# Router top-k threshold search moved to two passes over 16-bit integer keys, with a shorter lag in the output-projection/logits pipeline

A Trainium2 kernel in raw Bass, reviewed for correctness before it was run.

## The reference

~~~python
import numpy as np
import jax
import jax.numpy as jnp
def _softmax(x, axis=-1):
    return jax.nn.softmax(x, axis=axis)
def _gelu(x):
    return jax.nn.gelu(x, approximate=True)
def _silu(x):
    return jax.nn.silu(x)
def _sigmoid(x):
    return jax.nn.sigmoid(x)
def _layernorm(x, axis=-1, eps=1e-05):
    m = jnp.mean(x, axis=axis, keepdims=True)
    v = jnp.var(x, axis=axis, keepdims=True)
    return (x - m) / jnp.sqrt(v + eps)
def _scatter_add(tgt, idx, src, axis=0):
    return tgt.at[idx].add(src)
def _segment_sum(src, seg, n):
    return jax.ops.segment_sum(src, seg, n)
kernel_name = 'mk_xattn_ffn_d1_seqx_r4_236a9b'
def setup_inputs(seed: int=0):
    np.random.seed(seed)
    _w = jnp.asarray
    def _rec_inputs():
        import jax
        import jax.numpy as jnp
        _rk = jax.random.key(seed)
        x = -0.0002928 + 1 * jax.random.normal(jax.random.fold_in(_rk, 1), (2, 1024, 256), jnp.float32)
        _lenS = 1024 - jax.random.randint(jax.random.fold_in(_rk, 7), (2,), 0, max(1, 1024 // 4) + 1, jnp.int32)
        _lenS2 = 154 - jax.random.randint(jax.random.fold_in(_rk, 8), (2,), 0, max(1, 154 // 4) + 1, jnp.int32)
        _ctx_1024P = jax.random.normal(jax.random.fold_in(_rk, 11), (2, 16, 256), jnp.float32)
        _ctx_1024c = jax.random.dirichlet(jax.random.fold_in(_rk, 511), 0.3 * jnp.ones((16,), jnp.float32), (2, 154))
        _ctx_1024t = jnp.einsum('bsk,bkd->bsd', _ctx_1024c, _ctx_1024P)
        _ctx_1024t = _ctx_1024t * jax.lax.rsqrt(jnp.mean(jnp.square(_ctx_1024t)) + 1e-12) * 0.953939
        ctx_1024 = 0.000227908 + 0.99994 * (_ctx_1024t + 0.3 * jax.random.normal(jax.random.fold_in(_rk, 611), (2, 154, 256), jnp.float32))
        return (x, ctx_1024)
    x, ctx_1024 = _rec_inputs()
    def _L0_xattn_setup():
        import jax, jax.numpy as jnp
        import numpy as np
        HEADS = 16
        key = jax.random.key(seed)
        ks = jax.random.split(key, 6)
        b, n, m, dim = (2, 512, 128, 256)
        s = dim ** (-0.5)
        return {'x': jax.random.normal(ks[0], (b, n, dim), jnp.float32), 'mem': jax.random.normal(ks[1], (b, m, dim), jnp.float32), 'Wq': jax.random.normal(ks[2], (dim, dim), jnp.float32) * s, 'Wkv': jax.random.normal(ks[3], (dim, 2 * dim), jnp.float32) * s, 'Wout': jax.random.normal(ks[4], (dim, dim), jnp.float32) * s, 'bout': jnp.zeros((dim,), jnp.float32)}
    _L0_xattn_all = _L0_xattn_setup()
    _L0_xattn_in = {k: v for k, v in _L0_xattn_all.items() if k in ('Wq', 'Wkv', 'Wout', 'bout')}
    del _L0_xattn_all
    def _L0_ffn_setup():
        import jax, jax.numpy as jnp
        import numpy as np
        key = jax.random.key(seed)
        k0, k1, k2, k3 = jax.random.split(key, 4)
        B, S, D, F, E = (8, 512, 256, 512, 8)
        x = jax.random.normal(k0, (B, S, D), dtype=jnp.float32)
        Wg = jax.random.normal(k1, (D, E), dtype=jnp.float32) * 0.02
        W1 = jax.random.normal(k2, (E, D, F), dtype=jnp.float32) * 0.02
        W2 = jax.random.normal(k3, (E, F, D), dtype=jnp.float32) * 0.02
        return {'x': x, 'Wg': Wg, 'W1': W1, 'W2': W2}
    _L0_ffn_all = _L0_ffn_setup()
    _L0_ffn_in = {k: v for k, v in _L0_ffn_all.items() if k in ('Wg', 'W1', 'W2')}
    del _L0_ffn_all
    return {'x': x, 'ctx_1024': ctx_1024, 'L0_xattn_Wq': _L0_xattn_in['Wq'], 'L0_xattn_Wkv': _L0_xattn_in['Wkv'], 'L0_xattn_Wout': _L0_xattn_in['Wout'], 'L0_xattn_bout': _L0_xattn_in['bout'], 'L0_ffn_Wg': _L0_ffn_in['Wg'], 'L0_ffn_W1': _L0_ffn_in['W1'], 'L0_ffn_W2': _L0_ffn_in['W2']}
def reference(x, ctx_1024, L0_xattn_Wq, L0_xattn_Wkv, L0_xattn_Wout, L0_xattn_bout, L0_ffn_Wg, L0_ffn_W1, L0_ffn_W2):
    import jax
    import jax.numpy as jnp
    def _L0_xattn_ref(x, mem, Wq, Wkv, Wout, bout):
        import jax, jax.numpy as jnp
        import numpy as np
        HEADS = 16
        b, n, dim = x.shape
        h = HEADS
        d = dim // h
        scale = d ** (-0.5)
        mem_len = mem.shape[1]
        q = x @ Wq
        xc = jnp.concatenate((mem, x), axis=1)
        kv = xc @ Wkv
        k, v = jnp.split(kv, 2, axis=-1)
        def to_heads(t):
            bb, nn, _ = t.shape
            return t.reshape(bb, nn, h, d).transpose(0, 2, 1, 3)
        q, k, v = (to_heads(q), to_heads(k), to_heads(v))
        dots = jnp.einsum('bhid,bhjd->bhij', q, k) * scale
        j = dots.shape[-1]
        i_idx = jnp.arange(n)[:, None]
        j_idx = jnp.arange(j)[None, :]
        mask = j_idx > i_idx + mem_len
        dots = jnp.where(mask[None, None], -jnp.inf, dots)
        attn = jax.nn.softmax(dots, axis=-1)
        out = jnp.einsum('bhij,bhjd->bhid', attn, v)
        out = out.transpose(0, 2, 1, 3).reshape(b, n, dim)
        return out @ Wout + bout
    def _L0_ffn_ref(x, Wg, W1, W2):
        import jax, jax.numpy as jnp
        import numpy as np
        B, S, D = x.shape
        E = Wg.shape[1]
        T = B * S
        cap = max(1, T // E)
        xt = x.reshape(T, D)
        logits = xt @ Wg
        probs = jax.nn.softmax(logits, axis=-1)
        pT = probs.T
        _, top_idx = jax.lax.top_k(pT, cap)
        sel = jnp.zeros((E, T), dtype=bool).at[jnp.arange(E)[:, None], top_idx].set(True)
        masked = jnp.where(sel, pT, -jnp.inf)
        assigned = sel.any(axis=0)
        tok2exp = jnp.where(assigned, jnp.argmax(masked, axis=0), jnp.argmax(pT, axis=0))
        weights = jnp.take_along_axis(probs, tok2exp[:, None], axis=1)[:, 0]
        out = jnp.zeros_like(xt)
        for e in range(E):
            gate = jnp.where(tok2exp == e, weights, 0.0)
            h = jax.nn.gelu(xt @ W1[e], approximate=False) @ W2[e]
            out = out + gate[:, None] * h
        return out.reshape(B, S, D)
    x = x + _L0_xattn_ref(_layernorm(x, axis=-1), ctx_1024, L0_xattn_Wq, L0_xattn_Wkv, L0_xattn_Wout, L0_xattn_bout)
    x = x + _L0_ffn_ref(_layernorm(x, axis=-1), L0_ffn_Wg, L0_ffn_W1, L0_ffn_W2)
    return x
_drawn_inputs = setup_inputs
def setup_inputs(seed=0):
    import zlib
    import numpy as np
    out = dict(_drawn_inputs(seed))
    spreads = {'L0_xattn_bout': (0.0, 0.1)}
    factors = {'L0_ffn_Wg': 4.095, 'L0_ffn_W1': 3.907, 'L0_ffn_W2': 3.83}
    for name, (base, spread) in spreads.items():
        noise = np.random.default_rng([zlib.crc32(name.encode()), seed]).standard_normal(out[name].shape)
        drawn = base * np.exp(spread * noise) if base else spread * noise
        out[name] = jnp.asarray(drawn.astype(out[name].dtype))
    for name, factor in factors.items():
        out[name] = (out[name] * factor).astype(out[name].dtype)
    return out
~~~

## The kernel before

This version passed the check below.

Parts that the change does not touch are left out, as marked.

~~~python
from contextlib import ExitStack
import concourse.bass as bass
from concourse import mybir
F32 = mybir.dt.float32
BF16 = mybir.dt.bfloat16
I32 = mybir.dt.int32
U32 = mybir.dt.uint32
ALU = mybir.AluOpType
ACT = mybir.ActivationFunctionType
AX = mybir.AxisListType
P = 128
NB = 2
S = 1024
M = 154
D = 256
KT = D // P
H = 16
HD = D // H
NG = 4
GH = H // NG
J = M + S
JT = -(-J // P)
JP = JT * P
QT = S // P
T = NB * S
TT = T // P
E = 8
F = 512
FT = F // P
CAP = T // E
NS = (T + E * (P - 1)) // P + 1
SCALE = float(HD) ** -0.5
EPS = 1e-5
NPROD = 6
QPART = [0, 0, 1, 1, 0, 2]
KPART = [0, 1, 0, 1, 2, 0]
LAG = 8
NPIECES = 3
XW = 2 * D
RING = 4
NS = -(-NS // RING) * RING
NS_MOST = (T // P + E // 2) // RING * RING
NOWHERE = 1 << 20
KROWS = NPROD * HD
SROWS = KROWS + 2
VC = 32
SAFE = 40.0
NEG = -1.0e30
def first_query(t):
    return max(0, t * P - M)
STEP_TILES = [[0], [1], [2], [3, 8, 9], [4, 7], [5, 6]]
assert sorted(sum(STEP_TILES, [])) == list(range(JT))
STEPS = []
for _tiles in STEP_TILES:
    _col = first_query(_tiles[0]) if len(_tiles) == 1 else 0
    STEPS.append([])
    for _t in _tiles:
        STEPS[-1].append((_t, first_query(_t), _col))
        _col += S - first_query(_t)
    assert _col <= S
NSTEP = len(STEPS)
def max_pieces(qt):
    width, out = M + P * (qt + 1), []
    while width > 0:
        n = min(512, width)
        out.append((width - n, n))
        width -= n
    return out[::-1]
NPIECE = sum(len(max_pieces(qt)) for qt in range(QT))
# ... lines 70 to 76 left out
def halves(pieces):
    cut = min(range(1, len(pieces)), key=lambda i: abs(sum(p[2] - p[1] for p in pieces[:i]) - sum(p[2] - p[1] for p in pieces[i:])))
    return pieces[:cut], pieces[cut:]
VALUE_PIECES = [halves(sorted(((t, a, z, c0 - q0) for (t, q0, c0) in step for (a, z) in split_at_bank(q0, S)),
                              key=lambda p: -p[1])) for step in STEPS]
def xattn_ffn(nc, x, ctx, Wq, Wkv, Wout, bout, Wg, W1, W2, out, rows_d, qd, kd, force_shift=False):
    es = ExitStack()
    with es:
        def sb(name, shape, dt=F32):
            return es.enter_context(nc.sbuf_tensor(name, shape, dt))
        def sem(name):
            return es.enter_context(nc.semaphore(name))
# ... lines 89 to 92 left out
        VN = NB * JT * D
        v_all = wts[:, E * KT * F + E * FT * D - VN:].rearrange("p (b t n) -> p b t n", b=NB, t=JT)
        E_EARLY = (E * FT * D - VN) // (FT * D)
# ... lines 96 to 109 left out
        c0 += D
        icol = mid[:, c0:c0 + P].bitcast(I32)
        ic2 = mid[:, c0 + P:c0 + 2 * P].bitcast(I32)
        q_st = [sb(f"q_st{i}", [SROWS, GH, S], BF16) for i in range(2)]
        k_st = [sb(f"k_st{i}", [SROWS, GH, JP], BF16) for i in range(2)]
# ... lines 115 to 140 left out
        seen = sb("seen", [P, P])
        irow = sb("irow", [P, 1], I32)
        ir2 = sb("ir2", [P, 1], I32)
        fcol = sb("fcol", [P, P])
        frow = sb("frow", [P, 4])
# ... lines 146 to 151 left out
        bnd = sb("bnd", [P, 8])
        flag = sb("flag", [P, NB], I32)
        bmax = sb("bmax", [P, NB])
        ball = sb("ball", [P, NB])
        ps = es.enter_context(nc.psum_tensor("ps", [P, 4096], F32))
# ... lines 157 to 179 left out
        heads_made = sem("heads_made")
        dve_step = sem("dve_step")
        ve_done = sem("ve_done")
        sqrt_done = sem("sqrt_done")
# ... lines 184 to 224 left out
        pt_ready = sem("pt_ready")
        cnt_done = sem("cnt_done")
        tot_ready = sem("tot_ready")
        sel_done = sem("sel_done")
        selT_ready = sem("selT_ready")
        hot_done = sem("hot_done")
# ... lines 231 to 250 left out
        JOBS = jobs_of(0) + jobs_of(1)
        NBK = 7
        QK = [n for n, j in enumerate(JOBS) if j[0] in "qk"]
        TR = [n for n, j in enumerate(JOBS) if j[0] in "tc"]
        VJ = [n for n, j in enumerate(JOBS) if j[0] == "v"]
        PER_HALF = 5
        PER_B = PER_HALF * KT
        def stores(slot, n):
            return len([i for i in range(n) if i % NPIECES == slot])
        work_at = [0]
        def work(n):
# ... lines 262 to 274 left out
        xt2_sb = piece_f[:, 4 * D:6 * D].rearrange("p (a n) -> p a n", a=2)
        w1c_sb = [piece_f[:, i * KT * F:(i + 1) * KT * F] for i in range(2)]
        TE = TT * E
        route = [[v_st[i][:, :, :, :].rearrange("p t h c -> p (t h c)"), 0] for i in range(2)]
        def rwork(i, n):
            buf, at = route[i]
            route[i][1] += n
            assert route[i][1] <= JT * GH * VC
            return buf[:, at:at + n]
        r_probs = rwork(0, TE)
        r_max = rwork(0, TT)
        r_PT = rwork(0, P)
        r_junk = rwork(0, P)
        r_eq = rwork(0, P)
        r_sel = rwork(0, P)
        r_one = rwork(0, P)
        r_tmp = rwork(0, TE)
        r_hot = rwork(0, TE)
        r_te = rwork(1, TE)
        r_inc = rwork(1, TE)
        r_reset = rwork(1, TE)
        r_exp = rwork(1, NS)
        r_i128 = rwork(1, 16)
        r_e8 = rwork(1, E)
        r_nt = rwork(1, E)
        r_end = rwork(1, E)
        r_pos = rwork(1, TT)
        r_any = rwork(1, TT)
        r_gate = rwork(1, TT)
        r_tx = rwork(1, NS * E)
        r_ge = [rwork(1, P) for _ in range(2)]
        r_hotb = rwork(1, TE // 2).bitcast(BF16)
        r_posi = sb("r_posi", [P, 2, TT], I32)
        r_posf = sb("r_posf", [P, 2, TT])
        tok1 = sb("tok1", [P, TT])
        slot_tok = sb("slot_tok", [P, NS], U32)
        slot_gate = sb("slot_gate", [P, NS])
        nowhere = sb("nowhere", [P, NS])
        more = sb("more", [P, 1], I32)
        take_ix = [sb(f"take_ix{i}", [P, 1], U32) for i in range(RING)]
        give_ix = [sb(f"give_ix{i}", [P, 1], U32) for i in range(RING)]
        zero1 = sb("zero1", [P, 1], U32)
        r_texp = sb("r_texp", [P, NS], I32)
        ROUNDS = 15
        jint = sb("jint", [P, 4], I32)
        digit = sb("digit", [P, ROUNDS, 4], I32)
        cand = sb("cand", [P, 4], I32)
        mstep = sb("mstep", [P, 1], I32)
        ndig = sb("ndig", [P, 4])
        cnt_b = sb("cnt_b", [P, 4], BF16)
        lim = sb("lim", [P, 2])
        warm = sb("warm", [1, 1])
        rec = sb("rec", [P, 2, H])
        tok = sb("tok", [P, TT], I32)
        slot_no = sb("slot_no", [P, NS], I32)
        blk = es.enter_context(nc.Block())
        @blk.sync
        def _(sp):
            xr = x.rearrange("b (t p) d -> p (b t) d", p=P)
            n = TT // 4
            for i in range(4):
                sp.dma_start(xres[:, i * n:(i + 1) * n, :], xr[:, i * n:(i + 1) * n, :]).then_inc(x_in[i], 16)
                if i == 1:
                    sp.dma_start(wq_sb[:, :, :], Wq.rearrange("(k p) n -> p k n", p=P)).then_inc(w_in, 16)
                    sp.dma_start(wkv_sb[:, :, :], Wkv.rearrange("(k p) n -> p k n", p=P)).then_inc(w_in, 16)
            sp.dma_start(wout_sb[:, :, :], Wout.rearrange("(k p) n -> p k n", p=P)).then_inc(w2_small, 16)
            sp.dma_start(wg_sb[:, :, :], Wg.rearrange("(k p) n -> p k n", p=P)).then_inc(w2_small, 16)
            sp.dma_start(bias[:, :], bout.partition_broadcast(P)).then_inc(bias_in, 16)
            def store_pieces(i0, i1):
                for i in range(i0, i1):
                    kind, b, m, n0, w = JOBS[QK[i]]
                    sp.wait_ge(mid_done, i + 1)
                    sp.wait_ge(low_done, i + 1)
                    dst = (qd if kind == "q" else kd)[b, m, :, :, n0:n0 + w]
                    sp.dma_start(dst.rearrange("c p n -> p c n"), piece[:, i % NPIECES, :, 0:w]).then_inc(qk_out[i % NPIECES], 16)
            def stage(pa, b, m):
                for c in range(NPROD):
                    for st, src, part, w in ((q_st, qd, QPART, S), (k_st, kd, KPART, J)):
# ... lines 353 to 402 left out
        def _(pool):
# ... lines 404 to 410 left out
            nc.gpsimd.iota(irow[:, :], pattern=[[0, 1]], base=0, channel_multiplier=1).then_inc(iota_made, 1)
            nc.gpsimd.iota(jint[:, :], pattern=[[1, 4]], base=0, channel_multiplier=0).then_inc(iota_made, 1)
            nc.gpsimd.iota(tok[:, :], pattern=[[P, TT]], base=1, channel_multiplier=1).then_inc(iota_made, 1)
            nc.gpsimd.iota(slot_no[:, :], pattern=[[P, NS]], base=NOWHERE, channel_multiplier=1).then_inc(iota_made, 1)
# ... lines 415 to 435 left out
            pool.wait_ge(tri_made, 1)
            nc.gpsimd.affine_select(out=tri[:, :], in_=tri[:, :], compare_op=ALU.is_ge, fill=NEG,
                                    base=0, pattern=[[-1, P]], channel_multiplier=1).then_inc(tri_made, 1)
            nc.gpsimd.memset(zero1[:, :], 0).then_inc(tri_made, 1)
# ... lines 440 to 442 left out
            def load_v(pa, b, m):
                g = 2 * m + pa
                nc.gpsimd.tensor_copy(v_st[pa][:, :, :, 0:HD],
                                      v_all[:, bass.ds(b, 1), :, bass.ds(g * (GH * HD), GH * HD)]
                                      .rearrange("p b t (h c) -> p (b t) h c", h=GH)).then_inc(v_in, 1)
            for i in range(len(QK)):
                w = JOBS[QK[i]][4]
                if i == PER_B:
                    pool.wait_ge(bias_in, 16)
                    pool.wait_ge(xn_done, TT)
                    for t in range(TT):
                        nc.gpsimd.tensor_tensor(xres[:, t, :], xres[:, t, :], bias, ALU.add).then_inc(biased, 1)
                    pool.wait_ge(vcopy_done, len(VJ) // 2)
                    for pa in range(2):
                        load_v(pa, 0, 0)
# ... lines 458 to 462 left out
            over_partitions(1)
            pool.wait_ge(vcopy_done, len(VJ))
            with pool.Fori(0, NG - 1) as it:
                for pa in range(2):
# ... lines 467 to 471 left out
            def take(u, k, at):
                nc.gpsimd.tensor_tensor(take_ix[u][:, :], slot_tok[:, bass.ds(k, 1)], zero1[:, :], ALU.add).then_inc(took, 1)
                pool.wait_ge(took, at)
                pool.sem_inc(index_there, 1)
# ... lines 476 to 478 left out
            def give(u, k, at):
                pool.wait_ge(fy_done, k + 1 + 2)
                nc.gpsimd.tensor_tensor(give_ix[u][:, :], slot_tok[:, bass.ds(k, 1)], zero1[:, :], ALU.add).then_inc(took, 1)
                pool.wait_ge(took, at)
                pool.sem_inc(index_there, 1)
# ... lines 484 to 511 left out
        def _(act):
# ... lines 513 to 517 left out
            ntr = nqk = 0
            for jn, job in enumerate(JOBS):
                act.wait_ge(proj_ready, jn + 1)
                bk, b = bank(jn % NBK), job[1]
# ... lines 522 to 529 left out
                elif job[0] == "v":
                    nc.scalar.copy(v_all[:, b, job[2]:job[2] + 2, :], bk.rearrange("p (t n) -> p t n", t=2)).then_inc(vcopy_done, 1)
                else:
                    w, sl = job[4], nqk % NPIECES
                    if nqk >= NPIECES:
# ... lines 535 to 551 left out
            with act.Fori(0, NG) as it:
                for pa in range(2):
                    exps(it * 2 + pa)
            for t in range(TT + LAG + 1):
                if t >= 1 and t <= TT:
                    act.wait_ge(ont_ready, t)
# ... lines 558 to 609 left out
        def _(pe):
# ... lines 611 to 621 left out
            for jn, job in enumerate(JOBS):
# ... lines 623 to 652 left out
                else:
                    m, n0, w = job[2:]
                    pe.wait_ge(w_in, 32)
                    pe.wait_ge(tr_done, len(TR) // 2 * (b + 1))
                    for k in range(KT):
                        w_ap = (wq_sb if job[0] == "q" else wkv_sb)[:, k, m * P:(m + 1) * P]
# ... lines 659 to 662 left out
                while normed < len(QK) and QK[normed] <= jn - 2:
# ... lines 664 to 666 left out
                    normed += 1
            pe.wait_ge(vcopy_done, len(VJ))
            pe.wait_ge(lo_done, len(QK))
            pe.wait_ge(norm_done, len(QK))
            pe.wait_ge(low_done, len(QK))
            def scores(pa, s, r, g0):
                pe.wait_ge(exp_done, (g0 * NSTEP + s) * GH + r + 1)
# ... lines 674 to 677 left out
                last.then_inc(st_ready, 1)
            def values(pa, s, g0, half):
                pieces = VALUE_PIECES[s][half]
                if s == 0:
# ... lines 682 to 686 left out
                for (t, a, z, dc) in pieces:
                    for r in range(GH):
                        last = nc.tensor.matmul(o_ps[pa][32 * r:32 * r + 32, a:z], v_st[pa][:, t, r, :],
                                                pbuf[:, s % 2, r, a + dc:z + dc],
                                                start=(t == 0), stop=(t == STEP_TILES[-1][-1]), skip_group_check=True)
                if half == 1:
                    last.then_inc(pv_done, 1)
            def maxima(pa, g0):
# ... lines 695 to 714 left out
                pe.wait_ge(sh_in[pa], g0 // 2 * (16 * GH) + 16 * GH)
            def values_before(half, pa, s, g0, before_g):
                if s > 0:
                    values(pa, s - 1, g0, half)
                elif before_g is not None:
                    values(1 - pa, NSTEP - 1, before_g, half)
            def group(pa, g0, before_g=None):
                pe.wait_ge(qk_in[pa], g0 // 2 * (16 * 2 * NPROD) + 16 * 2 * NPROD)
# ... lines 723 to 737 left out
            group(1, 2 * NG - 1, 2 * NG - 2)
            for half in range(2):
                values(1, NSTEP - 1, 2 * NG - 1, half)
            pe.wait_ge(o_free, 2 * NG + 2)
            pe.wait_ge(w2_small, 32)
# ... lines 743 to 771 left out
            def logits(t):
# ... lines 773 to 776 left out
                last.then_inc(lg_ready, 1)
            for t in range(TT + LAG + 1):
                if t < TT:
                    rows_out(t)
                if 1 <= t <= TT:
                    back(t - 1)
                if 2 <= t <= TT + 1:
                    wout(t - 2)
                if 0 <= t - LAG - 1 < TT:
                    logits(t - LAG - 1)
                if 0 <= t - LAG < TT:
                    xt2(t - LAG)
            pe.wait_ge(probs_done, 1)
            nc.tensor.transpose(bank(0)[:, 0:P], r_probs, ident[:, :]).then_inc(pt_ready, 1)
            for i in range(ROUNDS):
                pe.wait_ge(cnt_done, i + 1)
                nc.tensor.matmul(bank(1)[:, 0:3], same_e[:, :], cnt_b[:, 0:3], start=True, stop=True).then_inc(tot_ready, 1)
            pe.wait_ge(cnt_done, ROUNDS + 1)
            nc.tensor.matmul(bank(1)[:, 0:1], same_e[:, :], cnt_b[:, 0:1], start=True, stop=True)
            nc.tensor.matmul(bank(2)[:, 0:1], prev_e[:, :], cnt_b[:, 1:2], start=True, stop=True).then_inc(tot_ready, 1)
            pe.wait_ge(sel_done, 1)
            nc.tensor.transpose(bank(0)[:, 0:P], r_sel, ident[:, :]).then_inc(selT_ready, 1)
            pe.wait_ge(hot_done, 1)
            nc.tensor.matmul(bank(1)[:, 0:TE], before[:, :], r_hotb, start=True, stop=True)
# ... lines 801 to 836 left out
            def tiles(k, nth, last):
                for u in range(RING):
                    if u + 1 < RING or not last:
                        ffn_w1((u + 1) % 2, k + u + 1)
                    if u + 2 < RING or not last:
                        ffn_xt((u + 2) % RING, k + u + 2, nth if u + 2 < RING else nth + 16)
                    ffn_w2(u % 2, k + u)
            first(0, 16)
# ... lines 845 to 853 left out
        def _(v):
            steps = [0]
            def seq(ins):
                steps[0] += 1
                ins.then_inc(dve_step, 1)
                v.wait_ge(dve_step, steps[0])
            v.sem_inc(o_free, 2)
            v.sem_inc(fy_done, 2)
# ... lines 862 to 864 left out
            def statistics(t, src):
                seq(nc.vector.bn_stats(stats[:, t, :], src))
                nc.vector.bn_aggr(mv[:, t, :], stats[:, t, :]).then_inc(dve_step, 1)
                steps[0] += 1
            def variances(c, done):
                v.wait_ge(dve_step, steps[0])
                nc.vector.tensor_scalar_add(ve[:, 4 * c:4 * c + 4], mv[:, 4 * c:4 * c + 4, 1], EPS).then_inc(done, 1)
            def normalise(c, rooted, src, dst, done):
                a, w = rstd[:, 4 * c:4 * c + 4], nt1[:, 4 * c:4 * c + 4]
                v.wait_ge(rooted, c + 1)
                seq(nc.vector.reciprocal(a, a))
                seq(nc.vector.tensor_tensor(w, a, a, ALU.mult))
                seq(nc.vector.tensor_tensor(w, w, ve[:, 4 * c:4 * c + 4], ALU.mult))
                seq(nc.vector.tensor_scalar(w, w, -0.5, 1.5, ALU.mult, ALU.add))
                seq(nc.vector.tensor_tensor(a, a, w, ALU.mult))
                for t in range(4 * c, 4 * c + 4):
                    nc.vector.tensor_scalar(dst(t), src(t), mv[:, t, 0:1], rstd[:, t:t + 1],
                                            ALU.subtract, ALU.mult).then_inc(done, 1)
            def stats_in(c):
                v.wait_ge(x_in[c], 16)
                for t in range(4 * c, 4 * c + 4):
                    nc.vector.bn_stats(stats[:, t, :], xres[:, t, :]).then_inc(dve_step, 1)
                    steps[0] += 1
                v.wait_ge(dve_step, steps[0])
                for t in range(4 * c, 4 * c + 4):
                    nc.vector.bn_aggr(mv[:, t, :], stats[:, t, :]).then_inc(dve_step, 1)
                    steps[0] += 1
                variances(c, ve_done)
            def rows_in(c):
                normalise(c, sqrt_done, lambda t: xres[:, t, :], lambda t: xn[:, t, :], xn_done)
            stats_in(0)
            stats_in(1)
            rows_in(0)
            rows_in(1)
            v.wait_ge(iota_made, 5)
            def indices(op, val):
                if op is None:
                    seq(nc.vector.tensor_copy(fcol[:, :], icol))
                    seq(nc.vector.tensor_copy(frow[:, 0:1], irow[:, :]))
                else:
                    seq(nc.vector.tensor_scalar(ic2, icol, val, None, op))
                    seq(nc.vector.tensor_scalar(ir2[:, :], irow[:, :], val, None, op))
                    seq(nc.vector.tensor_copy(fcol[:, :], ic2))
                    seq(nc.vector.tensor_copy(frow[:, 0:1], ir2[:, :]))
            indices(ALU.logical_shift_right, 4)
            nc.vector.tensor_scalar(heads[:, :], fcol[:, :], frow[:, 0:1], None, ALU.is_equal).then_inc(heads_made, 1)
            v.wait_ge(heads_made, 1)
            stats_in(2)
            stats_in(3)
            def constants():
                v.wait_ge(ident_made, 2)
                nc.vector.tensor_copy(ident_b[:, :], ident[:, :]).then_inc(pad_done, 1)
                indices(ALU.bitwise_and, E - 1)
                seq(nc.vector.tensor_scalar(same_e[:, :], fcol[:, :], frow[:, 0:1], None, ALU.is_equal))
                indices(ALU.logical_shift_right, 3)
                seq(nc.vector.tensor_scalar(prev_e[:, :], fcol[:, :], frow[:, 0:1], None, ALU.is_gt))
                seq(nc.vector.tensor_tensor(prev_e[:, :], prev_e[:, :], same_e[:, :], ALU.mult))
                indices(None, 0)
                seq(nc.vector.tensor_scalar(before[:, :], fcol[:, :], frow[:, 0:1], None, ALU.is_gt))
                seq(nc.vector.tensor_scalar(seen[:, :], fcol[:, :], frow[:, 0:1], None, ALU.is_ge))
                seq(nc.vector.memset(ones_b[:, :], 1.0))
                for i in range(ROUNDS):
                    seq(nc.vector.tensor_scalar(digit[:, i, :], jint[:, :], 28 - 2 * i, None, ALU.logical_shift_left))
            def norm_max(i):
                v.wait_ge(norm_ready, i + 1)
                nc.vector.reduce_max(n2[:, i:i + 1], bank(7)[:, 0:JOBS[QK[i]][4]], AX.X).then_inc(norm_done, 1)
            def bound(b):
                v.wait_ge(norm_done, PER_B * (b + 1))
                for m in range(KT):
                    o = b * PER_B + m * PER_HALF
                    seq(nc.vector.reduce_max(bnd[:, 0:1], n2[:, o:o + 2], AX.X))
                    seq(nc.vector.reduce_max(bnd[:, 1:2], n2[:, o + 2:o + PER_HALF], AX.X))
                    seq(nc.vector.tensor_tensor(bnd[:, 2 + m:3 + m], bnd[:, 0:1], bnd[:, 1:2], ALU.mult))
                nc.vector.tensor_tensor(bmax[:, b:b + 1], bnd[:, 2:3], bnd[:, 3:4], ALU.max).then_inc(bound_done, 1)
            def set_flag(b):
                v.wait_ge(all_max, b + 1)
                limit = (SAFE / SCALE) ** 2 if not force_shift else -1.0
                nc.vector.tensor_scalar(flag[:, b:b + 1], ball[:, b:b + 1], limit, None, ALU.is_gt).then_inc(flag_done, 1)
            for i in range(len(QK)):
                if i == 1:
                    rows_in(2)
                if i == 3:
                    rows_in(3)
                if i == PER_B:
                    norm_max(i - 1)
                    bound(0)
                    constants()
                kind, b, m, n0, w = JOBS[QK[i]]
                v.wait_ge(hi_done, i + 1)
                v.wait_ge(sq_done, i + 1)
                if i >= 2:
                    v.wait_ge(low_done, i - 1)
                nc.vector.tensor_tensor(rem[:, i % 2, 0:w], bank(QK[i] % NBK)[:, 0:w],
# ... lines 958 to 962 left out
                if i == 2 * PER_B - 2:
                    set_flag(0)
            norm_max(len(QK) - 1)
            bound(1)
            set_flag(1)
            def take_maxima(pa, g0):
                i = 0
                for r in range(GH):
                    for qt in range(QT):
                        for j, (c0, w) in enumerate(max_pieces(qt)):
                            v.wait_ge(mx_ready[pa], (g0 // 2) * (GH * NPIECE) + i + 1)
                            nc.vector.reduce_max(mx[:, r, qt, j:j + 1], o_ps[pa][:, 512 * (i % 2):512 * (i % 2) + w],
# ... lines 975 to 986 left out
            def masks(g0):
                for s in range(1, NSTEP):
                    for r in range(GH):
                        v.wait_ge(exp_done, (g0 * NSTEP + s) * GH + r + 1 + 2)
                        for (t, q0, c0) in STEPS[s]:
# ... lines 992 to 995 left out
                            a = pbuf[:, s % 2, r, c0:c0 + w]
                            last = nc.vector.scalar_tensor_tensor(a, a, 3.0e38, seen[:, off:off + w], ALU.min, ALU.mult)
                        last.then_inc(mask_done, 1)
            def take_outputs(pa, g0):
# ... lines 1000 to 1021 left out
            def normalise_heads(t):
# ... lines 1023 to 1027 left out
                nc.vector.tensor_tensor(on_sb[:, t % 2, :].rearrange("p (h c) -> p h c", c=HD), src[:, :, 0:HD],
                                        rec[:, t % 2, :, None].broadcast_to([P, H, HD]), ALU.mult).then_inc(on_done, 1)
            for t in range(TT + 2):
                if t < TT:
                    normalise_heads(t)
                u = t - 2
                if u >= 0:
                    v.wait_ge(wo_ready, u + 1)
                    nc.vector.tensor_tensor(rows[:, u, D:2 * D], xres[:, u, :], bank(4 + u % 2)[:, 0:D], ALU.add).then_inc(x1_done, 1)
                    v.wait_ge(x1_done, u + 1)
                    statistics(u, rows[:, u, D:2 * D])
                    if u % 4 == 3:
                        variances(u // 4, ve2_done)
                if u % 4 == 0 and u >= 4:
                    normalise(u // 4 - 1, sqrt2_done, lambda i: rows[:, i, D:2 * D], lambda i: rows[:, i, 0:D], xn2_done)
            normalise(TT // 4 - 1, sqrt2_done, lambda i: rows[:, i, D:2 * D], lambda i: rows[:, i, 0:D], xn2_done)
            seq(nc.vector.tensor_copy(tok1[:, :], tok[:, :]))
            seq(nc.vector.tensor_copy(nowhere[:, :], slot_no[:, :]))
            seq(nc.vector.memset(r_one, 1.0))
            rs3 = r_reset.rearrange("p (e t) -> p e t", e=E)
            seq(nc.vector.memset(r_reset, 1.0))
            seq(nc.vector.memset(rs3[:, :, 0:1], 0.0))
            seq(nc.vector.tensor_scalar(r_e8, fcol[:, 0:E], -1.0, float(E), ALU.mult, ALU.add))
            seq(nc.vector.tensor_scalar(r_i128, fcol[:, 0:16], float(P), None, ALU.mult))
            seq(nc.vector.tensor_copy(cand[:, :], digit[:, 0, :]))
            v.wait_ge(lg_ready, TT)
            lg = bank(7)[:, 0:TE].rearrange("p (t e) -> p t e", e=E)
            pr = r_probs.rearrange("p (t e) -> p t e", e=E)
            seq(nc.vector.reduce_max(r_max, lg, AX.X))
            nc.vector.tensor_tensor(pr, lg, r_max[:, :, None].broadcast_to([P, TT, E]), ALU.subtract).then_inc(lsub_done, 1)
            v.wait_ge(lexp_done, 1)
            seq(nc.vector.reduce_sum(r_max, pr, AX.X))
            seq(nc.vector.reciprocal(r_max, r_max))
            nc.vector.tensor_tensor(pr, pr, r_max[:, :, None].broadcast_to([P, TT, E]), ALU.mult).then_inc(probs_done, 1)
            v.wait_ge(pt_ready, 1)
            seq(nc.vector.tensor_copy(r_PT, bank(0)[:, 0:P]))
            for i in range(ROUNDS):
                for j in range(1, 4):
                    last = nc.vector.tensor_scalar((r_ge + [r_junk])[j - 1], r_PT, cand[:, j:j + 1].bitcast(F32), 0.0, ALU.is_ge, ALU.add,
                                                   accum_out=cnt_b[:, j - 1:j])
                last.then_inc(cnt_done, 1)
                v.wait_ge(tot_ready, i + 1)
                seq(nc.vector.tensor_scalar(ndig[:, 0:3], bank(1)[:, 0:3], float(CAP) - 0.5, 0.0, ALU.is_ge, ALU.add,
                                            accum_out=ndig[:, 3:4]))
                seq(nc.vector.tensor_scalar(mstep[:, :], ndig[:, 3:4], float(1 << (28 - 2 * i)), None, ALU.mult))
                seq(nc.vector.tensor_tensor(cand[:, 0:1], cand[:, 0:1], mstep[:, :], ALU.bitwise_or))
                if i < ROUNDS - 1:
                    seq(nc.vector.tensor_tensor(cand[:, 1:4], digit[:, i + 1, 1:4], cand[:, 0:1].broadcast_to([P, 3]), ALU.bitwise_or))
            thr = cand[:, 0:1].bitcast(F32)
            seq(nc.vector.tensor_scalar(r_junk, r_PT, thr, 0.0, ALU.is_gt, ALU.add, accum_out=cnt_b[:, 0:1]))
            nc.vector.tensor_scalar(r_eq, r_PT, thr, 0.0, ALU.is_equal, ALU.add, accum_out=cnt_b[:, 1:2]).then_inc(cnt_done, 1)
            v.wait_ge(cnt_done, ROUNDS + 1)
            seq(nc.vector.tensor_tensor_scan(r_junk, r_one, r_eq, 0.0, ALU.mult, ALU.add))
            v.wait_ge(tot_ready, ROUNDS + 1)
            seq(nc.vector.tensor_copy(lim[:, 1:2], bank(2)[:, 0:1]))
            seq(nc.vector.tensor_scalar(lim[:, 0:1], bank(1)[:, 0:1], -1.0, float(CAP), ALU.mult, ALU.add))
            seq(nc.vector.tensor_tensor(lim[:, 0:1], lim[:, 0:1], lim[:, 1:2], ALU.subtract))
            seq(nc.vector.scalar_tensor_tensor(r_eq, r_junk, lim[:, 0:1], r_eq, ALU.is_le, ALU.mult))
            nc.vector.scalar_tensor_tensor(r_sel, r_PT, thr, r_eq, ALU.is_gt, ALU.add).then_inc(sel_done, 1)
            v.wait_ge(selT_ready, 1)
            t3 = r_tmp.rearrange("p (t e) -> p t e", e=E)
            h3 = r_hot.rearrange("p (t e) -> p t e", e=E)
            seq(nc.vector.tensor_copy(r_tmp, bank(0)[:, 0:P]))
            seq(nc.vector.reduce_max(r_any, t3, AX.X))
            seq(nc.vector.tensor_scalar(r_any, r_any, -1.0, 1.0, ALU.mult, ALU.add))
            seq(nc.vector.tensor_tensor(t3, t3, r_any[:, :, None].broadcast_to([P, TT, E]), ALU.add))
            seq(nc.vector.tensor_tensor(h3, t3, pr, ALU.mult))
            seq(nc.vector.scalar_tensor_tensor(r_hot, r_tmp, -1.0, r_hot, ALU.add, ALU.add))
            seq(nc.vector.reduce_max(r_gate, h3, AX.X))
            seq(nc.vector.tensor_tensor(h3, h3, r_gate[:, :, None].broadcast_to([P, TT, E]), ALU.is_equal))
            seq(nc.vector.tensor_tensor(h3, h3, r_e8[:, None, :].broadcast_to([P, TT, E]), ALU.mult))
            seq(nc.vector.reduce_max(r_any, h3, AX.X))
            seq(nc.vector.tensor_tensor(h3, h3, r_any[:, :, None].broadcast_to([P, TT, E]), ALU.is_equal))
            nc.vector.tensor_copy(r_hotb, r_hot).then_inc(hot_done, 1)
            v.wait_ge(hot_done, 1)
            v.wait_ge(rank_ready, 1)
            te3 = r_te.rearrange("p (e t) -> p e t", e=E)
            in3 = r_inc.rearrange("p (e t) -> p e t", e=E)
            seq(nc.vector.tensor_copy(te3, bank(2)[:, 0:TE].rearrange("p (t e) -> p e t", e=E)))
            seq(nc.vector.tensor_tensor_scan(r_inc, r_reset, r_te, 0.0, ALU.mult, ALU.add))
            jk = r_junk.rearrange("p (e t) -> p e t", e=E)
            seq(nc.vector.tensor_tensor(jk, in3[:, :, TT - 1:TT].broadcast_to([P, E, TT]),
                                        r_i128[:, None, :].broadcast_to([P, E, TT]), ALU.is_gt))
            seq(nc.vector.reduce_sum(r_nt, jk, AX.X))
            seq(nc.vector.tensor_tensor_scan(r_end, r_one[:, 0:E], r_nt, 0.0, ALU.mult, ALU.add))
            seq(nc.vector.tensor_tensor(r_nt, r_end, r_nt, ALU.subtract))
            seq(nc.vector.tensor_scalar(r_nt, r_nt, float(P), None, ALU.mult))
            seq(nc.vector.tensor_tensor(in3, in3, te3, ALU.subtract))
            seq(nc.vector.tensor_tensor(in3, in3, r_nt[:, :, None].broadcast_to([P, E, TT]), ALU.add))
            seq(nc.vector.tensor_tensor(t3, bank(1)[:, 0:TE].rearrange("p (t e) -> p t e", e=E),
                                        r_inc.rearrange("p (e t) -> p t e", e=E), ALU.add))
            seq(nc.vector.tensor_tensor(t3, t3, h3, ALU.mult))
            seq(nc.vector.reduce_sum(r_pos, t3, AX.X))
            seq(nc.vector.tensor_copy(r_posi[:, 0, :], r_pos))
            seq(nc.vector.tensor_scalar(r_posi[:, 1, :], r_posi[:, 0, :], P.bit_length() - 1, None, ALU.logical_shift_right))
            seq(nc.vector.tensor_scalar(r_posi[:, 0, :], r_posi[:, 0, :], P - 1, None, ALU.bitwise_and))
            seq(nc.vector.tensor_copy(r_posf[:, :, :], r_posi[:, :, :]))
            seq(nc.vector.tensor_tensor(of_tile, r_posf[:, 1, :, None].broadcast_to([P, TT, NS]),
                                        fcol[:, None, 0:NS].broadcast_to([P, TT, NS]), ALU.is_equal))
            seq(nc.vector.tensor_tensor(hv[:, :, 0, :], of_tile, tok1[:, :, None].broadcast_to([P, TT, NS]), ALU.mult))
            seq(nc.vector.tensor_tensor(hv[:, :, 1, :], of_tile, r_gate[:, :, None].broadcast_to([P, TT, NS]), ALU.mult))
            for t in range(TT):
                if t >= RING:
                    v.wait_ge(slots_ready, t - RING + 1)
                nc.vector.tensor_scalar(in_tile[t % RING], fcol[:, :], r_posf[:, 0, t:t + 1], None, ALU.is_equal).then_inc(tile_made, 1)
            tx = r_tx.rearrange("p (j e) -> p j e", e=E)
            seq(nc.vector.tensor_tensor(tx, r_end[:, None, :].broadcast_to([P, NS, E]),
                                        fcol[:, 0:NS, None].broadcast_to([P, NS, E]), ALU.is_le))
            seq(nc.vector.reduce_sum(r_exp, tx, AX.X))
            nc.vector.tensor_scalar(r_texp[:, :], r_exp, float(E - 1), None, ALU.min).then_inc(texp_done, 1)
            nc.vector.tensor_scalar(more[:, :], r_end[:, E - 1:E], float(NS_MOST), None, ALU.is_gt).then_inc(texp_done, 1)
            v.wait_ge(slots_ready, TT)
            nc.vector.tensor_copy(slot_gate[:, :], bank(3)[:, NS:2 * NS]).then_inc(idx_done, 1)
            seq(nc.vector.scalar_tensor_tensor(nowhere[:, :], bank(3)[:, 0:NS], 0.0, nowhere[:, :], ALU.is_equal, ALU.mult))
            nc.vector.scalar_tensor_tensor(slot_tok[:, :], bank(3)[:, 0:NS], -1.0, nowhere[:, :], ALU.add, ALU.add).then_inc(idx_done, 1)
            def ffn_y(u, k, nth, left):
                v.wait_ge(fy_ready, k + 1 + 2)
# ... lines 1145 to 1147 left out
                nc.vector.scalar_tensor_tensor(y_sb[u], bank(6 + u % 2)[:, 0:D], slot_gate[:, bass.ds(k, 1)], xs_sb[u][:, D:XW],
                                               ALU.mult, ALU.add).then_inc(fy_done, 1)
            for u in range(RING):
                ffn_y(u, u, 16, None)
# ... lines 1152 to 1160 left out
_INS = ["x", "ctx_1024", "L0_xattn_Wq", "L0_xattn_Wkv", "L0_xattn_Wout", "L0_xattn_bout",
        "L0_ffn_Wg", "L0_ffn_W1", "L0_ffn_W2"]
_OUTS = [((NB, S, D), "float32")]
_SCRATCH = [("token_rows", (T, XW), F32),
            ("q_cut", (NB, KT, 3, P, S), BF16),
            ("k_cut", (NB, KT, 3, P, J), BF16)]
def kernel(**inputs):
# ... lines 1168 to 1172 left out
    for name in _INS:
        a = _np.ascontiguousarray(inputs[name])
        arrays[f"in_{name}"] = a
        args.append(nc.dram_tensor(f"in_{name}", a.shape, mybir.dt.from_np(a.dtype), kind="ExternalInput").ap())
    for i, (shape, dtype) in enumerate(_OUTS):
        args.append(nc.dram_tensor(f"out_{i}", shape, mybir.dt.from_np(_np.dtype(dtype)), kind="ExternalOutput").ap())
    for name, shape, dtype in _SCRATCH:
        args.append(nc.dram_tensor(name, shape, dtype, kind="Internal").ap())
# ... lines 1181 to 1184 left out
~~~

## The change

The per-expert capacity threshold was found by a 15-round radix search over fp32 bit patterns. It now runs 8 rounds on the upper 16 bits and 7 on the lower 14, with keys held as uint16 and candidates as exact fp32 integers. Each round but the last of a half prepares `nxt` while TensorE sums the counts, so only two short VectorE steps follow the total. `LAG` drops from 8 to 6, so the transposes and logits of the second normalisation start two trips earlier.

~~~diff
--- before.py
+++ after.py
@@ -4,8 +4,9 @@
 F32 = mybir.dt.float32
 BF16 = mybir.dt.bfloat16
 I32 = mybir.dt.int32
 U32 = mybir.dt.uint32
+U16 = mybir.dt.uint16
 ALU = mybir.AluOpType
 ACT = mybir.ActivationFunctionType
 AX = mybir.AxisListType
 P = 128
@@ -33,9 +34,9 @@
 EPS = 1e-5
 NPROD = 6
 QPART = [0, 0, 1, 1, 0, 2]
 KPART = [0, 1, 0, 1, 2, 0]
-LAG = 8
+LAG = 6
 NPIECES = 3
 XW = 2 * D
 RING = 4
 NS = -(-NS // RING) * RING
@@ -301,9 +302,12 @@
         r_pos = rwork(1, TT)
         r_any = rwork(1, TT)
         r_gate = rwork(1, TT)
         r_tx = rwork(1, NS * E)
-        r_ge = [rwork(1, P) for _ in range(2)]
+        r_ge = [rwork(1, P // 2).bitcast(U16) for _ in range(3)]
+        r_key = [rwork(0, P // 2).bitcast(U16) for _ in range(2)]
+        r_low = rwork(1, P)
+        r_int = rwork(1, P).bitcast(I32)
         r_hotb = rwork(1, TE // 2).bitcast(BF16)
         r_posi = sb("r_posi", [P, 2, TT], I32)
         r_posf = sb("r_posf", [P, 2, TT])
         tok1 = sb("tok1", [P, TT])
@@ -314,13 +318,15 @@
         take_ix = [sb(f"take_ix{i}", [P, 1], U32) for i in range(RING)]
         give_ix = [sb(f"give_ix{i}", [P, 1], U32) for i in range(RING)]
         zero1 = sb("zero1", [P, 1], U32)
         r_texp = sb("r_texp", [P, NS], I32)
-        ROUNDS = 15
+        LOW = 14
+        SHIFTS = [list(range(14, -1, -2)), list(range(LOW - 2, -1, -2))]
+        ROUNDS = len(SHIFTS[0]) + len(SHIFTS[1])
         jint = sb("jint", [P, 4], I32)
-        digit = sb("digit", [P, ROUNDS, 4], I32)
-        cand = sb("cand", [P, 4], I32)
-        mstep = sb("mstep", [P, 1], I32)
+        digit = sb("digit", [P, ROUNDS, 4])
+        cand = sb("cand", [P, 4])
+        nxt = sb("nxt", [P, 4])
         ndig = sb("ndig", [P, 4])
         cnt_b = sb("cnt_b", [P, 4], BF16)
         lim = sb("lim", [P, 2])
         warm = sb("warm", [1, 1])
@@ -922,10 +928,10 @@
                 indices(None, 0)
                 seq(nc.vector.tensor_scalar(before[:, :], fcol[:, :], frow[:, 0:1], None, ALU.is_gt))
                 seq(nc.vector.tensor_scalar(seen[:, :], fcol[:, :], frow[:, 0:1], None, ALU.is_ge))
                 seq(nc.vector.memset(ones_b[:, :], 1.0))
-                for i in range(ROUNDS):
-                    seq(nc.vector.tensor_scalar(digit[:, i, :], jint[:, :], 28 - 2 * i, None, ALU.logical_shift_left))
+                for i, sh in enumerate(SHIFTS[0] + SHIFTS[1]):
+                    seq(nc.vector.tensor_scalar(digit[:, i, :], jint[:, :], float(1 << sh), None, ALU.mult))
             def norm_max(i):
                 v.wait_ge(norm_ready, i + 1)
                 nc.vector.reduce_max(n2[:, i:i + 1], bank(7)[:, 0:JOBS[QK[i]][4]], AX.X).then_inc(norm_done, 1)
             def bound(b):
@@ -1060,31 +1066,48 @@
             seq(nc.vector.reciprocal(r_max, r_max))
             nc.vector.tensor_tensor(pr, pr, r_max[:, :, None].broadcast_to([P, TT, E]), ALU.mult).then_inc(probs_done, 1)
             v.wait_ge(pt_ready, 1)
             seq(nc.vector.tensor_copy(r_PT, bank(0)[:, 0:P]))
-            for i in range(ROUNDS):
-                for j in range(1, 4):
-                    last = nc.vector.tensor_scalar((r_ge + [r_junk])[j - 1], r_PT, cand[:, j:j + 1].bitcast(F32), 0.0, ALU.is_ge, ALU.add,
-                                                   accum_out=cnt_b[:, j - 1:j])
-                last.then_inc(cnt_done, 1)
-                v.wait_ge(tot_ready, i + 1)
-                seq(nc.vector.tensor_scalar(ndig[:, 0:3], bank(1)[:, 0:3], float(CAP) - 0.5, 0.0, ALU.is_ge, ALU.add,
-                                            accum_out=ndig[:, 3:4]))
-                seq(nc.vector.tensor_scalar(mstep[:, :], ndig[:, 3:4], float(1 << (28 - 2 * i)), None, ALU.mult))
-                seq(nc.vector.tensor_tensor(cand[:, 0:1], cand[:, 0:1], mstep[:, :], ALU.bitwise_or))
-                if i < ROUNDS - 1:
-                    seq(nc.vector.tensor_tensor(cand[:, 1:4], digit[:, i + 1, 1:4], cand[:, 0:1].broadcast_to([P, 3]), ALU.bitwise_or))
-            thr = cand[:, 0:1].bitcast(F32)
-            seq(nc.vector.tensor_scalar(r_junk, r_PT, thr, 0.0, ALU.is_gt, ALU.add, accum_out=cnt_b[:, 0:1]))
-            nc.vector.tensor_scalar(r_eq, r_PT, thr, 0.0, ALU.is_equal, ALU.add, accum_out=cnt_b[:, 1:2]).then_inc(cnt_done, 1)
+            bits = r_PT.bitcast(I32)
+            seq(nc.vector.tensor_scalar(r_int, bits, LOW, None, ALU.logical_shift_right))
+            seq(nc.vector.tensor_copy(r_key[0], r_int))
+            i = 0
+            for half, shifts in enumerate(SHIFTS):
+                if half == 1:
+                    seq(nc.vector.scalar_tensor_tensor(r_eq, r_key[0], cand[:, 0:1], r_low, ALU.is_equal, ALU.mult))
+                    seq(nc.vector.tensor_scalar(r_sel, r_key[0], cand[:, 0:1], float((1 << LOW) + 1), ALU.is_gt, ALU.mult))
+                    seq(nc.vector.tensor_tensor(r_key[1], r_sel, r_eq, ALU.add))
+                    seq(nc.vector.tensor_scalar(cand[:, :], digit[:, i, :], 1.0, None, ALU.add))
+                for n, sh in enumerate(shifts):
+                    for j in range(1, 4):
+                        last = nc.vector.tensor_scalar(r_ge[j - 1], r_key[half], cand[:, j:j + 1], 0.0, ALU.is_ge, ALU.add,
+                                                       accum_out=cnt_b[:, j - 1:j])
+                    last.then_inc(cnt_done, 1)
+                    if i == 0:
+                        seq(nc.vector.tensor_scalar(r_int, bits, (1 << LOW) - 1, None, ALU.bitwise_and))
+                        seq(nc.vector.tensor_scalar(r_low, r_int, 1.0, None, ALU.add))
+                    more_bits = n + 1 < len(shifts)
+                    if more_bits:
+                        nc.vector.tensor_scalar(nxt[:, :], digit[:, i + 1, :], cand[:, 0:1], None, ALU.add).then_inc(dve_step, 1)
+                        steps[0] += 1
+                    v.wait_ge(tot_ready, i + 1)
+                    seq(nc.vector.tensor_scalar(ndig[:, 0:3], bank(1)[:, 0:3], float(CAP) - 0.5, 0.0, ALU.is_ge, ALU.add,
+                                                accum_out=ndig[:, 3:4]))
+                    c = 4 if more_bits else 1
+                    seq(nc.vector.scalar_tensor_tensor(cand[:, 0:c], ndig[:, 3:4].broadcast_to([P, c]), float(1 << sh),
+                                                       (nxt if more_bits else cand)[:, 0:c], ALU.mult, ALU.add))
+                    i += 1
+            thr = cand[:, 0:1]
+            seq(nc.vector.tensor_scalar(r_junk, r_key[1], thr, 0.0, ALU.is_gt, ALU.add, accum_out=cnt_b[:, 0:1]))
+            nc.vector.tensor_scalar(r_eq, r_key[1], thr, 0.0, ALU.is_equal, ALU.add, accum_out=cnt_b[:, 1:2]).then_inc(cnt_done, 1)
             v.wait_ge(cnt_done, ROUNDS + 1)
             seq(nc.vector.tensor_tensor_scan(r_junk, r_one, r_eq, 0.0, ALU.mult, ALU.add))
             v.wait_ge(tot_ready, ROUNDS + 1)
             seq(nc.vector.tensor_copy(lim[:, 1:2], bank(2)[:, 0:1]))
             seq(nc.vector.tensor_scalar(lim[:, 0:1], bank(1)[:, 0:1], -1.0, float(CAP), ALU.mult, ALU.add))
             seq(nc.vector.tensor_tensor(lim[:, 0:1], lim[:, 0:1], lim[:, 1:2], ALU.subtract))
             seq(nc.vector.scalar_tensor_tensor(r_eq, r_junk, lim[:, 0:1], r_eq, ALU.is_le, ALU.mult))
-            nc.vector.scalar_tensor_tensor(r_sel, r_PT, thr, r_eq, ALU.is_gt, ALU.add).then_inc(sel_done, 1)
+            nc.vector.scalar_tensor_tensor(r_sel, r_key[1], thr, r_eq, ALU.is_gt, ALU.add).then_inc(sel_done, 1)
             v.wait_ge(selT_ready, 1)
             t3 = r_tmp.rearrange("p (t e) -> p t e", e=E)
             h3 = r_hot.rearrange("p (t e) -> p t e", e=E)
             seq(nc.vector.tensor_copy(r_tmp, bank(0)[:, 0:P]))
~~~

## The check

The check is the build for the chip, then a run in the instruction-level simulator with its race detector on. The run must end, and the outputs must be finite and agree with the reference within bounds. The ways it can end:

A. it passes
B. a data race: two accesses to the same memory (SBUF, PSUM or DRAM) that nothing orders, a PSUM bank conflict among them
C. a semaphore race: a wait that different increments can meet, or an increment or clear that is not ordered with a wait and can change what the wait sees
D. deadlock or hang: instructions wait on each other for ever, whether the build finds the cycle, the simulator stops, or the run times out
E. NaN or inf turns up in an output or on the way
F. wrong values: finite, but they differ from the reference by more than the check allows
G. a read of memory that was never written or still holds another tile's data, or an access out of bounds
H. the build refuses the kernel: no space, an operand or instruction that the hardware rules do not allow, or a check of the builder such as low-precision accumulation
I. the chip stops the program with an error

## The review, before the run

**Key width and exactness.** Probabilities are at most 1.0, which is 0x3F800000. Shifted right by `LOW = 14` that is 65024, so it fits uint16. The low part plus one lies in 1..16384, and the "above" marker is 16385. Everything is an integer below 2^24, so the fp32 ALU is exact. `cnt_b` in bf16 holds per-row counts of at most 128, also exact.

**Search arithmetic.** `SHIFTS[0]` is 14..0 (8 rounds) and `SHIFTS[1]` is 12..0 (7 rounds), so `ROUNDS` is still 15 and TensorE's loop matches. `nxt = digit[i+1] + cand[0]`, then `cand = ndig*2^sh + nxt`, gives the new base and its three candidates. On the last round of a half, `c = 1` updates only the base, in place.

The second half starts with `i = 8`, where `digit` holds j·4096, so `cand` is 1, 4097, 8193, 12289. Zero keys lie below every candidate and 16385 is always counted. The final `thr` is at most 16384, so `is_gt` and `is_equal` select the same sets as the old fp32 comparison. Ties still go through the unchanged scan.

**Ordering on VectorE.** `nxt` is not wrapped in `seq`, but it increments `dve_step` and advances `steps[0]`. The following `seq` on `ndig` waits for both, before `nxt` is read. `cand` is rewritten only after `v.wait_ge(tot_ready, i + 1)` and that `seq`, so the count instructions have finished with it. `r_int` is reused at `i == 0` after the copy into `r_key[0]` has been waited for. `r_low` is complete long before half 1.

**Cross-engine.** `cnt_done` rises once per round plus once at the end, 16 in all, matching `ROUNDS + 1`. `cnt_b` is rewritten only after `tot_ready`. `bank(1)` is rewritten only after the next `cnt_done`, which follows the `ndig` read. `r_sel` is scratch in half 1, but its final write precedes `sel_done`.

**Space.** Each route holds 10·4·32 = 1280 columns. Route 0 uses 1040 + 128 = 1168. Route 1, with `NS = 24`, uses 688 + 192 + 128 + 128 + 64 = 1200. The assertion holds. Outside the routes, `mstep` leaves and `nxt` adds a net 12 bytes per partition.

**Initialisation.** All four columns of `digit`, `cand`, `nxt` and `ndig` are written before use.

**Operand rules.** Pointer scalars are fp32. Shift and mask work on int32 in and out with integer immediates, as `indices` already does. Mixed uint16/fp32 inputs are converted per stream. `accum_out` to bf16 was already accepted; only the main output became uint16. All operands start in the same quadrant.

**`LAG = 6`, the least trusted place.**
- `xt2(0)` now runs on TensorE trip 6 and needs the second normalisation of tiles 0–3.
- VectorE issues that at `u = 4`, its trip 6, after `wo_ready >= 5`.
- `wout(4)` and `rows_out(6)` both precede `xt2(0)` within TensorE's trip 6, so the dependency just closes.
- The same holds for `xt2(4)` at trip 10 with `wout(8)`, and for `xt2(8)` at trip 14 with `wout(12)`.
- `xt2(12)` at trip 18 needs `wout(15)` from trip 17. So 6 is the smallest legal value on these two engines.

ScalarE's square root is in lines left out. It must come no later than its trip 6, because `ont_ready` 7 needs `back(6)`, which is behind `xt2(0)`. It must also precede any wait for `xt2(0)`. `ve2_done` for the first group is reachable at trip 5, and VectorE wants the root at trip 6, so placement at trip 5 or 6 is natural. A root at trip 7 would have worked with 8 and would deadlock with 6. Bank use does not depend on `LAG`: `xt2` and `logits` already overlapped `rows_out` at 8.

Chances: A 0.80, B 0.02, C 0.01, D 0.09, E 0.005, F 0.025, G 0.01, H 0.035, I 0.005.

Forecast: A.

## The result

The version passed the check.

## An earlier try

An earlier version of this change deadlocked:

~~~text
DeadlockException: Deadlock detected!
simulate(): machine quiescent with 18 timeline(s) still parked — deadlock:
  core 0 I-1313: parked on SemWait { wait: SyncWait { sync_type: semaphore, id: 176, ant_name: Some("xt2_ready"), wait_mode: sem_ge_imm, wait_value: Some(1), wait_reg: None }, receive_overhead_ns: 8 }
  core 0 I-1315: parked on DeviceAcquire { device: Engine { engine: Activation, component: WAIT_STAGE }, role: OTHER, parts: DeviceParts { mask: 65535, mode: 0 } }
  core 0 I-377: parked on SemWait { wait: SyncWait { sync_type: semaphore, id: 175, ant_name: Some("xn2_done"), wait_mode: sem_ge_imm, wait_value: Some(4), wait_reg: None }, receive_overhead_ns: 0 }
  core 0 I-3988: parked on DeviceAcquire { device: Engine { engine: PE, component: WAIT_STAGE }, role: OTHER, parts: DeviceParts { mask: 65535, mode: 0 } }
  core 0 I-3988: parked on SemWait { wait: SyncWait { sync_type: semaphore, id: 175, ant_name: Some("xn2_done"), wait_mode: sem_ge_imm, wait_value: Some(1), wait_reg: None }, receive_overhead_ns: 29 }
  core 0 I-3989: parked on DeviceAcquire { device: Engine { engine: PE, component: WAIT_STAGE }, role: OTHER, parts: DeviceParts { mask: 65535, mode: 0 } }
[cut]
~~~

From that version to this one:

~~~diff
--- before.py
+++ after.py
@@ -29,19 +29,19 @@
 F = 512
 FT = F // P
 CAP = T // E
 NS = (T + E * (P - 1)) // P + 1
 SCALE = float(HD) ** -0.5
 EPS = 1e-5
 NPROD = 6
 QPART = [0, 0, 1, 1, 0, 2]
 KPART = [0, 1, 0, 1, 2, 0]
-LAG = 5
+LAG = 6
 NPIECES = 3
 XW = 2 * D
 RING = 4
 NS = -(-NS // RING) * RING
 NS_MOST = (T // P + E // 2) // RING * RING
 NOWHERE = 1 << 20
 KROWS = NPROD * HD
 SROWS = KROWS + 2
 VC = 32
~~~

## Which parts matter

Each of these was run through the same check:

- the change without its part at lines 37 to 37 (from `LAG = 8`) of the kernel before: passed the check

## Why

**The lag.** TensorE runs, in trip t, `rows_out(t)`, `back(t - 1)`, `wout(t - 2)`, `logits(t - LAG - 1)` and then `xt2(t - LAG)`. VectorE runs `normalise_heads(t)`, then with `u = t - 2` waits at `v.wait_ge(wo_ready, u + 1)`. When `u % 4 == 0 and u >= 4` it then normalises group `u // 4 - 1`. Group 0 is therefore normalised on VectorE trip 6 (u = 4), after `wo_ready` 5.

With `LAG = 6`, `xt2(0)` is the last work of TensorE trip 6. `rows_out(6)` and `wout(4)` stand before it in that same trip, so VectorE can reach group 0 while TensorE waits. The count repeats: `xt2(4)` is in trip 10 behind `wout(8)`, and `xt2(8)` is in trip 14 behind `wout(12)`. `xt2(12)` is in trip 18, and the last group needs `wout(15)` from trip 17. For the first three groups the margin is a few statements within one trip.

The earlier try shows the slip. With `LAG = 5`, `xt2(0)` closes TensorE trip 5, and `wout(4)` comes in trip 6, behind it. On VectorE the wait for `wo_ready` 5 stands before the normalisation of group 0. So `xt2(0)` waits for group 0, group 0 waits for `wout(4)`, and `wout(4)` is queued behind `xt2(0)`.

The tool shows a TensorE instruction parked on `xn2_done` at value 1. The waits on `xt2_ready` 1 and `xn2_done` 4 are for work that follows. VectorE's own parked wait is not among the printed lines, so that leg comes from the code. VectorE may even stop earlier, in `normalise_heads(6)`, whose waits are left out. The only difference between the two versions is the lag, so the runs decide this point.

**The key split.** A probability of 1.0 is 0x3F800000, and shifted by `LOW = 14` it gives 65024, inside uint16. A `LOW` of 13 would give 130048 and overflow (not run). The eight shifts 14..0 and seven shifts 12..0 cover the 30 bits the old search covered, and `ROUNDS` stays 15 for TensorE's loop. Apart from the raw bit patterns, which are only shifted and masked, the keys, candidates and counts are integers below 2^24, which the Trainium skill's "VectorE: DVE Perf Modes" gives as the limit for exact integers in the fp32 engine.

**The second half.** A key is 0 below the chosen upper part, the low bits plus one at it, and 16385 above it. The plus one in `seq(nc.vector.tensor_scalar(r_low, r_int, 1.0, None, ALU.add))` keeps a zero low part distinct from "below". Without it, keys whose low part is zero would merge with those below (not run). `cand` restarts at 1 + j·4096 to match.

**The early `nxt`.** It is issued before the total arrives and is not wrapped in `seq`. It still carries `.then_inc(dve_step, 1)` followed by `steps[0] += 1`. The next `seq`, on `ndig`, waits for a count that includes it, and only then does the update of `cand` read `nxt`. Dropping the `steps[0] += 1` would leave every later `seq` wait short, by one for each early `nxt` issued so far (not run).

**Counts shared with TensorE.** `cnt_done` rises once per round and once at the end, 16 in all. `cnt_b` is rewritten only after `v.wait_ge(tot_ready, i + 1)`.

**What the runs separate.** With the lag left at 8, the rest of the change passed, so the search holds without the new lag. The evidence does not print where ScalarE takes its square root; the pass shows only that it is early enough at 6. `LAG = 7` was not run, and no slip in the search was run.

## On a chip

The pass does not show how much time the uint16 keys, the early `nxt` or the shorter lag save on a chip; no timing is shown. The order of `nxt` before its reader rests on a semaphore in the code, which the Trainium skill's "VectorE: DVE Perf Modes" calls for, since the pipeline drain alone does not make a same-engine read-after-write safe.

## The review in hindsight

The review was right. Its deciding step was the trip count for `LAG = 6`: "`wout(4)` and `rows_out(6)` both precede `xt2(0)` within TensorE's trip 6, so the dependency just closes." It went on to conclude "So 6 is the smallest legal value on these two engines", and the earlier try with 5 deadlocked on `xn2_done`, as that count implies.

The search was closed by numbers: 65024 for the largest upper key, 16385 for the marker, and 1168 and 1200 columns against 1280. The run with the lag left at 8 agrees that this part stands alone.

The doubt kept for deadlock rested on ScalarE lines that are left out. The remark that a root at trip 7 would hang at lag 6 fits the printed order but was not run.

## What to carry to other kernels

When the lag of a software pipeline is shortened, write out the trip in which each engine issues the producer and the consumer, and then the order inside that trip. If the consumer waits in an in-order queue ahead of work its producer needs, the kernel hangs: here a lag of 6 passed and a lag of 5 deadlocked. Here a result produced per group of four, one trip after the group's last member, sets the limit, not the per-tile chain. When an instruction is issued early without its own wait, check that its increment is counted in the wait that precedes its reader.
